# Page-table staging in the attention phase and the first weight split in the output projection

A Trainium2 kernel in raw Bass, reviewed for correctness before it was run.

## The reference

~~~python
import numpy as np
import jax
import jax.numpy as jnp
def _softmax(x, axis=-1):
    return jax.nn.softmax(x, axis=axis)
def _gelu(x):
    return jax.nn.gelu(x, approximate=True)
def _silu(x):
    return jax.nn.silu(x)
def _sigmoid(x):
    return jax.nn.sigmoid(x)
def _layernorm(x, axis=-1, eps=1e-05):
    m = jnp.mean(x, axis=axis, keepdims=True)
    v = jnp.var(x, axis=axis, keepdims=True)
    return (x - m) / jnp.sqrt(v + eps)
def _scatter_add(tgt, idx, src, axis=0):
    return tgt.at[idx].add(src)
def _segment_sum(src, seg, n):
    return jax.ops.segment_sum(src, seg, n)
kernel_name = 'mk_adaln_ffn_d2_seqx_r8_e9e77b'
def setup_inputs(seed: int=0):
    np.random.seed(seed)
    _w = jnp.asarray
    def _rec_inputs():
        import jax
        import jax.numpy as jnp
        _rk = jax.random.key(seed)
        x = -0.0003929 + 0.9999 * jax.random.normal(jax.random.fold_in(_rk, 1), (64, 32, 512), jnp.float32)
        _lenS = 32 - jax.random.randint(jax.random.fold_in(_rk, 7), (64,), 0, max(1, 32 // 4) + 1, jnp.int32)
        _lenS2 = 32 - jax.random.randint(jax.random.fold_in(_rk, 8), (64,), 0, max(1, 32 // 4) + 1, jnp.int32)
        itok_B_8_3872 = jax.random.randint(jax.random.fold_in(_rk, 11), (64,), 8, 3873, jnp.int32)
        itok_Bx16_0_63 = jax.random.randint(jax.random.fold_in(_rk, 12), (64, 16), 0, 64, jnp.int32)
        itok_B_207_1644 = jax.random.randint(jax.random.fold_in(_rk, 13), (64,), 207, 1645, jnp.int32)
        return (x, itok_B_8_3872, itok_Bx16_0_63, itok_B_207_1644)
    x, itok_B_8_3872, itok_Bx16_0_63, itok_B_207_1644 = _rec_inputs()
    def _L0_cond_setup():
        import math
        import jax, jax.numpy as jnp
        import numpy as np
        H, N, B, L = (32, 64, 16, 512)
        DT_MIN, DT_MAX = (0.001, 0.1)
        def _get_kernel(log_dt, C, log_A_real, A_imag, length):
            Cc = C[..., 0] + 1j * C[..., 1]
            dt = jnp.exp(log_dt)
            A = -jnp.exp(log_A_real) + 1j * A_imag
            dtA = A * dt[:, None]
            P = dtA[:, :, None] * jnp.arange(length, dtype=jnp.float32)
            Cs = Cc * (jnp.exp(dtA) - 1.0) / A
            K = 2.0 * jnp.einsum('hn,hnl->hl', Cs, jnp.exp(P)).real
            return K
        key = jax.random.key(seed)
        ks = jax.random.split(key, 6)
        u = jax.random.normal(ks[0], (B, H, L), dtype=jnp.float32)
        length = jax.random.randint(ks[1], (B,), 0, L)
        log_dt = jax.random.uniform(ks[2], (H,), dtype=jnp.float32) * (math.log(DT_MAX) - math.log(DT_MIN)) + math.log(DT_MIN)
        C = jax.random.normal(ks[3], (H, N, 2), dtype=jnp.float32)
        log_A_real = jnp.log(0.5 * jnp.ones((H, N), dtype=jnp.float32))
        A_imag = math.pi * jnp.broadcast_to(jnp.arange(N, dtype=jnp.float32), (H, N))
        D = jax.random.normal(ks[4], (H,), dtype=jnp.float32)
        return {'u': u, 'length': length, 'log_dt': log_dt, 'C': C, 'log_A_real': log_A_real, 'A_imag': A_imag, 'D': D}
    _L0_cond_all = _L0_cond_setup()
    _L0_cond_in = {k: v for k, v in _L0_cond_all.items() if k in ('log_dt', 'C', 'log_A_real', 'A_imag', 'D')}
    del _L0_cond_all
    def _L0_ffn_setup():
        import jax, jax.numpy as jnp
        import numpy as np
        BATCH, TOK, DIM, OUT = (4, 256, 512, 512)
        E, R, TOP_K = (8, 16, 2)
        SCALING = 16.0 / R
        key = jax.random.key(seed)
        ks = jax.random.split(key, 6)
        return {'x': jax.random.normal(ks[0], (BATCH, TOK, DIM), dtype=jnp.float32), 'W_base': jax.random.normal(ks[1], (OUT, DIM), dtype=jnp.float32) / np.sqrt(DIM), 'b_base': jax.random.normal(ks[2], (OUT,), dtype=jnp.float32) * 0.01, 'W_gate': jax.random.normal(ks[3], (E, DIM), dtype=jnp.float32) * 0.01, 'A': jax.random.normal(ks[4], (E, R, DIM), dtype=jnp.float32) / np.sqrt(DIM), 'B': jax.random.normal(ks[5], (OUT, OUT // OUT * R * 0 + R), dtype=jnp.float32)[None].repeat(E, 0) * 0.0 + jax.random.normal(ks[5], (E, OUT, R), dtype=jnp.float32) * 0.02}
    _L0_ffn_all = _L0_ffn_setup()
    _L0_ffn_in = {k: v for k, v in _L0_ffn_all.items() if k in ('W_base', 'b_base', 'W_gate', 'A', 'B')}
    del _L0_ffn_all
    def _L1_cond_setup():
        import jax, jax.numpy as jnp
        import numpy as np
        B, S, HID = (4, 128, 512)
        D, HQ, HK = (128, 32, 8)
        PAGES, PSIZE, NPP = (64, 32, 16)
        THETA = 10000.0
        EPS = 1e-06
        SCALE = 1.0 / float(np.sqrt(D))
        def _rmsnorm(t, w):
            var = jnp.mean(t * t, axis=-1, keepdims=True)
            return t * jax.lax.rsqrt(var + EPS) * w
        def _rope(t, pos):
            inv_freq = 1.0 / THETA ** (jnp.arange(0, D, 2, dtype=jnp.float32) / D)
            freqs = pos[..., None].astype(jnp.float32) * inv_freq
            cos = jnp.cos(freqs)[:, :, None, :]
            sin = jnp.sin(freqs)[:, :, None, :]
            t1, t2 = (t[..., :D // 2], t[..., D // 2:])
            return jnp.concatenate([t1 * cos - t2 * sin, t2 * cos + t1 * sin], axis=-1)
        key = jax.random.key(seed)
        ks = jax.random.split(key, 10)
        x = jax.random.normal(ks[0], (B, S, HID), jnp.float32)
        Wq = jax.random.normal(ks[1], (HQ * D, HID), jnp.float32) * 0.02
        Wk = jax.random.normal(ks[2], (HK * D, HID), jnp.float32) * 0.02
        Wv = jax.random.normal(ks[3], (HK * D, HID), jnp.float32) * 0.02
        Wo = jax.random.normal(ks[4], (HID, HQ * D), jnp.float32) * 0.02
        q_norm_w = jax.random.uniform(ks[5], (D,), jnp.float32)
        k_norm_w = jax.random.uniform(ks[6], (D,), jnp.float32)
        k_cache = jax.random.normal(ks[7], (PAGES, PSIZE, HK, D), jnp.float32)
        v_cache = jax.random.normal(ks[8], (PAGES, PSIZE, HK, D), jnp.float32)
        block_table = jnp.arange(B * NPP, dtype=jnp.int32).reshape(B, NPP)
        cache_seqlens = jax.random.randint(ks[9], (B,), 0, 475).astype(jnp.int32)
        return dict(x=x, Wq=Wq, Wk=Wk, Wv=Wv, Wo=Wo, q_norm_w=q_norm_w, k_norm_w=k_norm_w, k_cache=k_cache, v_cache=v_cache, block_table=block_table, cache_seqlens=cache_seqlens)
    _L1_cond_all = _L1_cond_setup()
    _L1_cond_in = {k: v for k, v in _L1_cond_all.items() if k in ('Wq', 'Wk', 'Wv', 'Wo', 'q_norm_w', 'k_norm_w', 'k_cache', 'v_cache')}
    del _L1_cond_all
    def _L1_ffn_setup():
        import jax, jax.numpy as jnp
        import numpy as np
        D_IN = 512
        D_OUT = 512
        RANK = 16
        NUM_EXPERTS = 8
        TOP_K = 2
        SCALING = 32.0 / RANK
        key = jax.random.key(seed)
        ks = jax.random.split(key, 6)
        x = jax.random.normal(ks[0], (4, 256, D_IN), dtype=jnp.float32)
        W_base = jax.random.normal(ks[1], (D_OUT, D_IN), dtype=jnp.float32) * (1.0 / np.sqrt(D_IN))
        b_base = jax.random.normal(ks[2], (D_OUT,), dtype=jnp.float32) * 0.01
        W_router = jax.random.normal(ks[3], (NUM_EXPERTS, D_IN), dtype=jnp.float32) * 0.01
        A_stack = jax.random.uniform(ks[4], (NUM_EXPERTS, RANK, D_IN), dtype=jnp.float32, minval=-1.0, maxval=1.0) * (1.0 / np.sqrt(D_IN))
        B_stack = jax.random.normal(ks[5], (NUM_EXPERTS, D_OUT, RANK), dtype=jnp.float32) * 0.02
        return {'x': x, 'W_base': W_base, 'b_base': b_base, 'W_router': W_router, 'A_stack': A_stack, 'B_stack': B_stack}
    _L1_ffn_all = _L1_ffn_setup()
    _L1_ffn_in = {k: v for k, v in _L1_ffn_all.items() if k in ('W_base', 'b_base', 'W_router', 'A_stack', 'B_stack')}
    del _L1_ffn_all
    return {'x': x, 'itok_B_8_3872': itok_B_8_3872, 'itok_Bx16_0_63': itok_Bx16_0_63, 'itok_B_207_1644': itok_B_207_1644, 'L0_cond_log_dt': _L0_cond_in['log_dt'], 'L0_cond_C': _L0_cond_in['C'], 'L0_cond_log_A_real': _L0_cond_in['log_A_real'], 'L0_cond_A_imag': _L0_cond_in['A_imag'], 'L0_cond_D': _L0_cond_in['D'], 'L0_ffn_W_base': _L0_ffn_in['W_base'], 'L0_ffn_b_base': _L0_ffn_in['b_base'], 'L0_ffn_W_gate': _L0_ffn_in['W_gate'], 'L0_ffn_A': _L0_ffn_in['A'], 'L0_ffn_B': _L0_ffn_in['B'], 'L1_cond_Wq': _L1_cond_in['Wq'], 'L1_cond_Wk': _L1_cond_in['Wk'], 'L1_cond_Wv': _L1_cond_in['Wv'], 'L1_cond_Wo': _L1_cond_in['Wo'], 'L1_cond_q_norm_w': _L1_cond_in['q_norm_w'], 'L1_cond_k_norm_w': _L1_cond_in['k_norm_w'], 'L1_cond_k_cache': _L1_cond_in['k_cache'], 'L1_cond_v_cache': _L1_cond_in['v_cache'], 'L1_ffn_W_base': _L1_ffn_in['W_base'], 'L1_ffn_b_base': _L1_ffn_in['b_base'], 'L1_ffn_W_router': _L1_ffn_in['W_router'], 'L1_ffn_A_stack': _L1_ffn_in['A_stack'], 'L1_ffn_B_stack': _L1_ffn_in['B_stack']}
def reference(x, itok_B_8_3872, itok_Bx16_0_63, itok_B_207_1644, L0_cond_log_dt, L0_cond_C, L0_cond_log_A_real, L0_cond_A_imag, L0_cond_D, L0_ffn_W_base, L0_ffn_b_base, L0_ffn_W_gate, L0_ffn_A, L0_ffn_B, L1_cond_Wq, L1_cond_Wk, L1_cond_Wv, L1_cond_Wo, L1_cond_q_norm_w, L1_cond_k_norm_w, L1_cond_k_cache, L1_cond_v_cache, L1_ffn_W_base, L1_ffn_b_base, L1_ffn_W_router, L1_ffn_A_stack, L1_ffn_B_stack):
    import jax
    import jax.numpy as jnp
    def _L0_cond_ref(u, length, log_dt, C, log_A_real, A_imag, D):
        import math
        import jax, jax.numpy as jnp
        import numpy as np
        H, N, B, L = (32, 64, 16, 512)
        DT_MIN, DT_MAX = (0.001, 0.1)
        def _get_kernel(log_dt, C, log_A_real, A_imag, length):
            Cc = C[..., 0] + 1j * C[..., 1]
            dt = jnp.exp(log_dt)
            A = -jnp.exp(log_A_real) + 1j * A_imag
            dtA = A * dt[:, None]
            P = dtA[:, :, None] * jnp.arange(length, dtype=jnp.float32)
            Cs = Cc * (jnp.exp(dtA) - 1.0) / A
            K = 2.0 * jnp.einsum('hn,hnl->hl', Cs, jnp.exp(P)).real
            return K
        Bq, Hq, Lq = u.shape
        mask = (jnp.arange(Lq) < length[:, None]).astype(u.dtype)
        u_m = u * mask[:, None, :]
        kernel = _get_kernel(log_dt, C, log_A_real, A_imag, Lq)
        n = 2 * Lq
        k_f = jnp.fft.rfft(kernel, n=n)
        u_f = jnp.fft.rfft(u_m, n=n)
        y = jnp.fft.irfft(u_f * k_f, n=n)[..., :Lq]
        y = y + u_m * D[:, None]
        return y * mask[:, None, :]
    def _L0_ffn_ref(x, W_base, b_base, W_gate, A, B):
        import jax, jax.numpy as jnp
        import numpy as np
        BATCH, TOK, DIM, OUT = (4, 256, 512, 512)
        E, R, TOP_K = (8, 16, 2)
        SCALING = 16.0 / R
        result = jnp.einsum('bnd,od->bno', x, W_base) + b_base
        logits = jnp.einsum('bnd,ed->bne', x, W_gate)
        probs = jax.nn.softmax(logits.astype(jnp.float32), axis=-1)
        top_p, top_i = jax.lax.top_k(probs, TOP_K)
        top_p = top_p / jnp.sum(top_p, axis=-1, keepdims=True)
        top_p = top_p.astype(x.dtype)
        route_w = jnp.sum(jax.nn.one_hot(top_i, E, dtype=x.dtype) * top_p[..., None], axis=-2)
        h = jnp.einsum('bnd,erd->bner', x, A)
        hw = h * route_w[..., None]
        delta = jnp.einsum('bner,eor->bno', hw, B)
        return result + delta * SCALING
    def _L1_cond_ref(x, Wq, Wk, Wv, Wo, q_norm_w, k_norm_w, k_cache, v_cache, block_table, cache_seqlens):
        import jax, jax.numpy as jnp
        import numpy as np
        B, S, HID = (4, 128, 512)
        D, HQ, HK = (128, 32, 8)
        PAGES, PSIZE, NPP = (64, 32, 16)
        THETA = 10000.0
        EPS = 1e-06
        SCALE = 1.0 / float(np.sqrt(D))
        def _rmsnorm(t, w):
            var = jnp.mean(t * t, axis=-1, keepdims=True)
            return t * jax.lax.rsqrt(var + EPS) * w
        def _rope(t, pos):
            inv_freq = 1.0 / THETA ** (jnp.arange(0, D, 2, dtype=jnp.float32) / D)
            freqs = pos[..., None].astype(jnp.float32) * inv_freq
            cos = jnp.cos(freqs)[:, :, None, :]
            sin = jnp.sin(freqs)[:, :, None, :]
            t1, t2 = (t[..., :D // 2], t[..., D // 2:])
            return jnp.concatenate([t1 * cos - t2 * sin, t2 * cos + t1 * sin], axis=-1)
        bsz, seqlen, _ = x.shape
        q = jnp.einsum('bsd,ed->bse', x, Wq).reshape(bsz, seqlen, HQ, D)
        k = jnp.einsum('bsd,ed->bse', x, Wk).reshape(bsz, seqlen, HK, D)
        v = jnp.einsum('bsd,ed->bse', x, Wv).reshape(bsz, seqlen, HK, D)
        q = _rmsnorm(q, q_norm_w)
        k = _rmsnorm(k, k_norm_w)
        pos = cache_seqlens[:, None] + jnp.arange(seqlen)[None, :]
        q = _rope(q, pos)
        k = _rope(k, pos)
        L = NPP * PSIZE
        kc = k_cache[block_table].reshape(bsz, L, HK, D)
        vc = v_cache[block_table].reshape(bsz, L, HK, D)
        k_all = jnp.concatenate([kc, k], axis=1)
        v_all = jnp.concatenate([vc, v], axis=1)
        valid_c = jnp.arange(L)[None, :] < cache_seqlens[:, None]
        valid = jnp.concatenate([valid_c, jnp.ones((bsz, seqlen), dtype=bool)], axis=1)
        rep = HQ // HK
        k_all = jnp.repeat(k_all, rep, axis=2)
        v_all = jnp.repeat(v_all, rep, axis=2)
        scores = jnp.einsum('bqhd,bkhd->bhqk', q, k_all) * SCALE
        scores = jnp.where(valid[:, None, None, :], scores, -1e+30)
        probs = jax.nn.softmax(scores, axis=-1)
        o = jnp.einsum('bhqk,bkhd->bqhd', probs, v_all)
        o = o.reshape(bsz, seqlen, HQ * D)
        return jnp.einsum('bse,de->bsd', o, Wo)
    def _L1_ffn_ref(x, W_base, b_base, W_router, A_stack, B_stack):
        import jax, jax.numpy as jnp
        import numpy as np
        D_IN = 512
        D_OUT = 512
        RANK = 16
        NUM_EXPERTS = 8
        TOP_K = 2
        SCALING = 32.0 / RANK
        orig_shape = x.shape
        xf = x.reshape(-1, D_IN)
        logits = xf @ W_router.T
        probs = jax.nn.softmax(logits, axis=-1)
        topk_p, topk_i = jax.lax.top_k(probs, TOP_K)
        topk_p = topk_p / jnp.sum(topk_p, axis=-1, keepdims=True)
        combine = jnp.sum(jax.nn.one_hot(topk_i, NUM_EXPERTS, dtype=xf.dtype) * topk_p[..., None], axis=1)
        h = jnp.einsum('nd,erd->ner', xf, A_stack)
        h = h * combine[..., None]
        lora_out = jnp.einsum('ner,eor->no', h, B_stack) * SCALING
        base_out = xf @ W_base.T + b_base
        out = base_out + lora_out
        return out.reshape(orig_shape[:-1] + (D_OUT,))
    x = x + _L0_ffn_ref(_L0_cond_ref(x, itok_B_8_3872, L0_cond_log_dt, L0_cond_C, L0_cond_log_A_real, L0_cond_A_imag, L0_cond_D), L0_ffn_W_base, L0_ffn_b_base, L0_ffn_W_gate, L0_ffn_A, L0_ffn_B)
    x = x + _L1_ffn_ref(_L1_cond_ref(x, L1_cond_Wq, L1_cond_Wk, L1_cond_Wv, L1_cond_Wo, L1_cond_q_norm_w, L1_cond_k_norm_w, L1_cond_k_cache, L1_cond_v_cache, itok_Bx16_0_63, itok_B_207_1644), L1_ffn_W_base, L1_ffn_b_base, L1_ffn_W_router, L1_ffn_A_stack, L1_ffn_B_stack)
    return x
_drawn_inputs = setup_inputs
def setup_inputs(seed=0):
    import zlib
    import numpy as np
    out = dict(_drawn_inputs(seed))
    spreads = {'L0_cond_log_A_real': (-0.6931471824645996, 0.2)}
    factors = {'L0_ffn_b_base': 8.0,
     'L1_cond_Wq': 2.712,
     'L1_cond_Wk': 8.0,
     'L1_cond_Wv': 8.0,
     'L1_cond_q_norm_w': 4.692,
     'L1_cond_k_norm_w': 8.0,
     'L1_cond_k_cache': 2.721,
     'L1_ffn_b_base': 200.0,
     'L1_ffn_W_router': 8.0,
     'L1_ffn_A_stack': 8.0,
     'L1_ffn_B_stack': 8.0}
    for name, (base, spread) in spreads.items():
        noise = np.random.default_rng([zlib.crc32(name.encode()), seed]).standard_normal(out[name].shape)
        drawn = base * np.exp(spread * noise) if base else spread * noise
        out[name] = jnp.asarray(drawn.astype(out[name].dtype))
    for name, factor in factors.items():
        out[name] = (out[name] * factor).astype(out[name].dtype)
    return out
~~~

## The kernel before

This version passed the check below.

Parts that the change does not touch are left out, as marked.

~~~python
from contextlib import ExitStack
import math
import numpy as np
import concourse.bass as bass
from concourse import mybir
F32 = mybir.dt.float32
F32R = mybir.dt.float32r
I32 = mybir.dt.int32
U32 = mybir.dt.uint32
ALU = mybir.AluOpType
ACT = mybir.ActivationFunctionType
AX = mybir.AxisListType
P = 128
B, S, L = 64, 32, 512
T = B * S
KB = L // P
NS = 64
HP = S // 2
E, R = 8, 16
HQ, HK, D = 32, 8, 128
REP = HQ // HK
PAGES, PSIZE, NPP = 64, 32, 16
LK = NPP * PSIZE
NKEY = LK + S
NT = T // P
BPT = P // S
KC = LK // P
PPT = P // PSIZE
KT = PAGES // PPT
NQU = HK + HK // REP
THETA, EPS = 10000.0, 1e-6
NEG = -1e30
KPW = P + L
MAGIC = 1.5 * 2.0 ** 23
# ... lines 35 to 38 left out
PI_SAFE = 3.1415925
NMUL = 48
C_ID = 0
C_IOTA = C_ID + P
C_EXPAND = C_IOTA + LK
C_FREQ = C_EXPAND + P
C_MUL = C_FREQ + D // 2
C_DESC = C_MUL + NMUL
C_ROW = C_DESC + E
C_REV = C_ROW + KB
C_MOD = C_REV + KB
C_ALL = C_MOD + 1
# ... lines 51 to 73 left out
def credits(eng, sem, n):
    for _ in range(n):
        eng.nop().then_inc(sem, 1)
def spread(ap, axis, n):
    ap = ap.unsqueeze(axis)
    shape = list(ap.shape)
# ... lines 80 to 105 left out
def s4d_taps(nc, ps, dram, taps, cst, um, mrow, k_t):
    with ExitStack() as ctx:
        sb = lambda n, s, d=F32: ctx.enter_context(nc.sbuf_tensor("s4_" + n, s, d))
        sem = lambda n: ctx.enter_context(nc.semaphore("s4_" + n))
        TB = 4
# ... lines 111 to 133 left out
        with nc.Block() as block:
            @block.sync
            def _(e):
                e.dma_start(cst[:, :], dram["cst"]).then_inc(s_in, 16)
                for half in range(2):
                    src = bass.AP(tensor=dram["L0_cond_log_dt"].tensor, offset=half, ap=[[0, NS], [2, HP]])
                    e.dma_start(raw[half * NS:(half + 1) * NS, 0, :], src, allow_slow_non_contiguous=True).then_inc(s_in, 16)
                e.dma_start(raw[:, 1, :], dram["log_a"]).then_inc(s_in, 16)
                e.dma_start(ai[:, :], dram["a_imag"]).then_inc(s_in, 16)
                e.dma_start(cc[:, :, :], dram["c"]).then_inc(s_in, 16)
                e.dma_start(dvec[:, :], dram["L0_cond_D"].rearrange("(o h) -> o h", o=1)).then_inc(s_in, 16)
                src = bass.AP(tensor=dram["itok_B_8_3872"].tensor, offset=0, ap=[[0, P], [1, B]])
                e.dma_start(leni[:, :], src).then_inc(s_len, 16)
                for k in range(KB):
                    e.dma_start(um[:, k, :, :], dram["x_rev"][k * P:(k + 1) * P, :, :]).then_inc(s_x, 16)
# ... lines 149 to 156 left out
                with e.Fori(0, KT // TB - 1) as i:
                    for q in range(TB):
                        store(i * TB + q, q)
                        e.dma_start(k_in[:, q, :], dram["k_cache"][bass.ds((i * TB + q + TB) * P, P), :]).then_inc(s_ki[q], 16)
                for q in range(TB):
                    store(KT - TB + q, q)
# ... lines 163 to 170 left out
            def _(e):
                line = Line(e, s_v)
                v = lambda f: line(f(e))
                v(lambda e: e.memset(zeros[:, :], 0.0))
                e.wait_ge(s_in, 16 * 7)
                flat = lambda x: x.rearrange("p a b -> p (a b)")
                w = [small[:, i, :] for i in range(12)]
# ... lines 178 to 230 left out
            def _(e):
                line = Line(e, s_g)
                v = lambda f: line(f(e))
                e.wait_ge(s_len, 16)
                e.wait_ge(s_in, 16 * 7)
                v(lambda e: e.tensor_copy(lenf[:, :], leni[:, :]))
                for k in range(KB):
# ... lines 238 to 243 left out
            def _(e):
# ... lines 245 to 248 left out
                with e.Fori(0, KT // TB) as i:
                    for q in range(TB):
                        e.wait_ge(s_ko[q], i * 16)
                        for half in range(2):
                            heads = slice(half * HK // 2, (half + 1) * HK // 2)
                            e.wait_ge(s_kt, (i * TB + q) * 2 + half + 1)
                            e.activation(k_out[:, q, :, heads, :].rearrange("p n g k -> p g n k"),
                                         ps[:, 4 + 2 * (q % 2) + half, :].rearrange("p (g n k) -> p g n k", n=PPT, k=PSIZE),
                                         ACT.Copy).then_inc(s_kc, 1)
            @block.tensor
            def _(e):
                e.wait_ge(s_in, 16 * 7)
                def turn_keys(first, end):
                    with e.Fori(first, end) as i:
# ... lines 263 to 281 left out
def convolve(nc, ps, dram, taps, cst, um, mrow, y_t, cos, sin):
    TB, YB, H = 8, 4, D // 2
    with ExitStack() as ctx:
        sb = lambda n, s, d=F32: ctx.enter_context(nc.sbuf_tensor("cv_" + n, s, d))
        sem = lambda n: ctx.enter_context(nc.semaphore("cv_" + n))
# ... lines 287 to 295 left out
        def load(e, h, q):
            src = bass.AP(tensor=taps.tensor, offset=h * KPW + 1, ap=[[1, P], [1, L]])
            e.dma_start(toe[:, q, :], src).then_inc(s_toe[q], 16)
        with nc.Block() as block:
            @block.sync
            def _(e):
                for q in range(TB):
                    load(e, q, q)
                for q in range(BPT):
                    src = bass.AP(tensor=dram["itok_B_207_1644"].tensor, offset=q, ap=[[0, S], [BPT, NT]])
                    e.dma_start(leni[q * S:(q + 1) * S, :], src, allow_slow_non_contiguous=True).then_inc(s_len, 16)
                with e.Fori(0, S // TB - 1) as i:
                    for q in range(TB):
# ... lines 309 to 331 left out
            def _(e):
                line = Line(e, s_g)
                v = lambda g: line(g(e))
                e.wait_ge(s_len, 16 * BPT)
                v(lambda e: e.tensor_copy(pos[:, :], leni[:, :]))
                v(lambda e: e.tensor_scalar(pos[:, :], pos[:, :], cst[:, C_MOD:C_MOD + 1], None, ALU.add))
# ... lines 338 to 347 left out
def rope_tables(e, sem, cos, sin, nw, ta, tb):
    H = D // 2
# ... lines 350 to 358 left out
def ffn(nc, ps, dram, names, tag, act, src, out, scaling, cst, halves=None, tables=None):
    w_n, b_n, g_n, a_n, lb_n = names
    NB = T // 512
    with ExitStack() as ctx:
        sb = lambda n, s, d=F32: ctx.enter_context(nc.sbuf_tensor(f"f{tag}_{n}", s, d))
        sem = lambda n: ctx.enter_context(nc.semaphore(f"f{tag}_{n}"))
# ... lines 365 to 385 left out
        with nc.Block() as block:
            @block.sync
            def _(e):
                e.dma_start(g[:, :, :], dram[g_n].rearrange("(k p) e -> p k e", p=P)).then_inc(s_g, 16)
                e.dma_start(bias[:, :], dram[b_n]).then_inc(s_in, 16)
                e.dma_start(a[:, :, :], dram[a_n].rearrange("(k p) r -> p k r", p=P)).then_inc(s_in, 16)
                e.dma_start(w[:, :, :], dram[w_n].rearrange("(k p) o -> p k o", p=P)).then_inc(s_in, 16)
                e.dma_start(lb[:, :], dram[lb_n]).then_inc(s_in, 16)
                if tables:
                    for kind, name in enumerate(("L1_cond_q_norm_w", "L1_cond_k_norm_w")):
                        row = bass.AP(tensor=dram[name].tensor, offset=0, ap=[[0, P], [1, D]])
                        e.dma_start(nw[:, kind, :], row).then_inc(s_nw, 16)
                def load(i):
                    cols = slice(i * 512, (i + 1) * 512)
                    e.dma_start(resid[:, i % 2, :, :], src[:, cols].rearrange("(k p) n -> p k n", p=P)).then_inc(s_res[i % 2], 16)
                load(0)
                load(1)
# ... lines 403 to 419 left out
            def _(e):
# ... lines 421 to 445 left out
                credits(e, s_ev, KB)
                e.wait_ge(s_in, 16 * 4)
                for i in range(NB):
                    e.wait_ge(s_wx, i + 1)
# ... lines 450 to 465 left out
            def _(e):
                for i in range(NB):
                    e.wait_ge(s_lt, i + 1)
                    e.activation(lgt[:, i * 512:(i + 1) * 512], ps[0:E, 4 + i, :], ACT.Copy).then_inc(s_lc, 1)
                e.wait_ge(s_v, done["gap"])
                e.activation(e2[:, :], d[:, :], ACT.Exp).then_inc(s_e2, 1)
                for i in range(NB):
                    e.wait_ge(s_rt, i + 1)
                    e.activation(route_t[:, i % 2, :], ps[0:E, 7, :], ACT.Copy).then_inc(s_rte, 1)
                    wait(e, s_hw, i)
                    e.wait_ge(s_we, i + 1)
                    e.activation(wexp[:, :], ps[:, 5, :], ACT.Copy).then_inc(s_wx, 1)
                    if halves:
                        for ob in range(KB):
                            e.wait_ge(s_ev, KB * (i + 1) + ob + 1)
                            e.activation(halves[0][:, ob, i * 512:(i + 1) * 512], resid[:, i % 2, ob, :],
                                         ACT.Copy).then_inc(s_hi, 1)
            @block.tensor
            def _(e):
# ... lines 485 to 493 left out
                last.then_inc(s_lg, 1)
                e.wait_ge(s_in, 16 * 4)
                def turn_weights(i):
                    e.wait_ge(s_v, done["route"])
# ... lines 498 to 501 left out
                def expand(i):
                    wait(e, s_wx, i)
                    e.wait_ge(s_rte, i + 1)
                    e.matmul(ps[:, 5, :], cst[0:E, C_EXPAND:C_EXPAND + P], route_t[:, i % 2, :],
                             start=True, stop=True).then_inc(s_we, 1)
                for i in range(NB):
                    cols = slice(i * 512, (i + 1) * 512)
# ... lines 509 to 525 left out
                    for ob in range(KB):
                        e.matmul(ps[:, 1 + ob, :], lb[:, ob * P:(ob + 1) * P], hw[:, :],
                                 start=False, stop=True).then_inc(s_mm, 1)
def wait(eng, sem, value):
    if not isinstance(value, int) or value > 0:
# ... lines 531 to 544 left out
class Weights:
    def __init__(self, nc, ctx, tag, src):
        self.src = src
        self.raw = ctx.enter_context(nc.sbuf_tensor(f"{tag}_raw", [P, KB, 512], F32))
        self.hi = ctx.enter_context(nc.sbuf_tensor(f"{tag}_hi", [P, 2 * KB, 512], F32R))
        self.lo = ctx.enter_context(nc.sbuf_tensor(f"{tag}_lo", [P, 2 * KB, 512], F32R))
        self.s_raw, self.s_hi, self.s_lo, self.s_passed = (
            ctx.enter_context(nc.semaphore(f"{tag}_{n}")) for n in ("s_raw", "s_hi", "s_lo", "s_passed"))
    def load(self, e, c, chunk):
        wait(e, self.s_lo, c * KB)
        src = self.src[bass.ds(chunk, 1), :, :] if not isinstance(chunk, int) else self.src[chunk:chunk + 1, :, :]
        e.dma_start(self.raw[:, :, :], src.rearrange("o (k p) n -> p (o k) n", p=P)).then_inc(self.s_raw, 16)
    def pick(self, part, c, k):
        row = (c % 2) * KB + k
        row = slice(row, row + 1) if isinstance(row, int) else bass.ds(row, 1)
        return part[:, row, :].rearrange("p o n -> p (o n)")
    def high(self, e, c, k):
        e.wait_ge(self.s_raw, c * 16 + 16)
        e.activation(self.pick(self.hi, c, k), self.raw[:, k, :], ACT.Copy).then_inc(self.s_hi, 1)
    def low(self, e, c, k):
        e.wait_ge(self.s_hi, c * KB + k + 1)
# ... lines 566 to 578 left out
def project(nc, ps, dram, cst, xh, xl, ta, tb, qk_t, v_own):
    H = D // 2
    with ExitStack() as ctx:
        sb = lambda n, s, d=F32: ctx.enter_context(nc.sbuf_tensor("pr_" + n, s, d))
        sem = lambda n: ctx.enter_context(nc.semaphore("pr_s_" + n))
# ... lines 584 to 600 left out
        with nc.Block() as block:
            @block.sync
            def _(e):
                w.load(e, 0, 0)
                def step(i, j, u, live):
                    if live(0) and j % NT == 0:
                        w.load(e, chunk(i, j) + 1, chunk(i, j) + 1)
                    if live(6):
# ... lines 609 to 612 left out
                        e.dma_start(qk_t[t * BPT:(t + 1) * BPT, :, cols].rearrange("b d x -> d b x"),
                                    stage[:, q, :].rearrange("p (b x) -> p b x", b=BPT)).then_inc(s_st[q], 16)
                steps(e, step)
                for c, t, n in values:
# ... lines 617 to 624 left out
            def _(e):
                for k in range(KB):
                    w.high(e, 0, k)
                def step(i, j, u, live):
# ... lines 629 to 635 left out
                    if live(6):
# ... lines 637 to 639 left out
                        e.activation(stage[:, q, :].rearrange("p (b h s) -> p h b s", b=BPT, h=REP),
                                     ps[:, 4 + q, :].rearrange("p (h b s) -> p h b s", b=BPT, h=REP),
                                     ACT.Copy).then_inc(s_stage, 1)
                    if live(2):
                        m, r = u - 2, (j - 2) % 4
# ... lines 645 to 650 left out
                for c, t, n in values:
# ... lines 652 to 654 left out
                    e.wait_ge(s_proj, n + 1)
                    e.activation(stage[:, t % 2, :], ps[:, t % 4, :], ACT.Copy).then_inc(s_stage, 1)
            @block.vector
            def _(e):
# ... lines 659 to 692 left out
            def _(e):
                def step(i, j, u, live):
                    if live(3):
                        m, q = u - 3, (j - 3) % 2
                        wait_apart(e, w.s_passed, (s_qr, m - 1), (s_qn, m + 1))
                        for half in range(2):
                            a, b = slice(half * H, half * H + H), slice(H - half * H, D - half * H)
                            ins = e.tensor_tensor(heads(m2[:, q, :])[:, :, a], heads(qn[:, q, :])[:, :, b],
                                                  table(tb, i, j - 3, a), ALU.mult)
                        ins.then_inc(s_m2, 1)
                steps(e, step)
            @block.tensor
            def _(e):
                def step(i, j, u, live):
# ... lines 707 to 712 left out
                    if live(5):
                        m, q = u - 5, (j - 5) % 2
                        wait(e, s_stage, m - 1)
                        e.wait_ge(s_qr, m + 1)
                        for h in range(REP):
                            last = e.transpose(ps[:, 4 + q, h * P:(h + 1) * P], qr[:, q, h * D:(h + 1) * D], cst[:, C_ID:C_ID + P])
                        last.then_inc(s_t, 1)
                steps(e, step)
                e.wait_ge(s_qn, NQU * NT)
                for c, t, n in values:
                    if t == 0:
                        e.wait_ge(w.s_lo, (c + 1) * KB)
                    e.wait_ge(s_stage, n - 3)
                    w.multiply(e, ps[:, t % 4, :], xh, xl, t, c).then_inc(s_proj, 1)
def attention(nc, ps, dram, cst, k_t, qk_t, v_own, o_t):
    UB = HK
    PER = 2 * UB
    OWN = 2
    SC = 1.0 / math.sqrt(D)
    with ExitStack() as ctx:
        sb = lambda n, s, d=F32: ctx.enter_context(nc.sbuf_tensor("at_" + n, s, d))
        sem = lambda n: ctx.enter_context(nc.semaphore("at_" + n))
        leni = sb("leni", [P, B], I32)
        lenf = sb("lenf", [P, B])
        page = sb("page", [P, B * KC], I32)
        pagef = sb("pagef", [P, B * KC])
        rows = sb("rows", [P, B * KC], U32)
        page_k = sb("page_k", [P, B * NPP], I32)
        pagef_k = sb("pagef_k", [P, B * NPP])
        rows_k = sb("rows_k", [P, B * NPP], U32)
        idx = sb("idx", [P, 2, KC], U32)
        idx_k = sb("idx_k", [P, 2, NPP], U32)
        kt = sb("kt", [P, 2, NPP, HK * PSIZE])
        v_raw = sb("v_raw", [P, 2, KC, HK * D])
        v_new = sb("v_new", [S, 2, HK * D])
        qk = sb("qk", [P, 2, NQU * P])
        k_hi, k_lo = (sb(n, [P, 4, LK], F32R) for n in ("k_hi", "k_lo"))
        q_hi, q_lo = (sb(n, [P, 4, P], F32R) for n in ("q_hi", "q_lo"))
        mask = sb("mask", [P, 2, NKEY])
        sm = sb("sm", [P, 2, NKEY])
        pr = sb("pr", [P, 4, NKEY])
        mx, nm, su, ri = (sb(n, [P, 4]) for n in ("mx", "nm", "su", "ri"))
        pt = sb("pt", [P, 2, LK])
        pt_new = sb("pt_new", [S, 2, P])
        ot = sb("ot", [P, 2, UB * P])
        s_rows = sem("rows")
        s_in, s_v, s_one, s_hi, s_lo, s_idx, s_mask, s_s, s_max, s_nm, s_e, s_ri, s_pn, s_c, s_pt, s_pv, s_o = (
            sem(n) for n in ("in", "v", "one", "hi", "lo", "idx", "mask", "s", "max", "nm", "e", "ri", "pn", "c",
                             "pt", "pv", "o"))
        s_passed = [sem("passed_pool"), sem("passed_vector")]
        s_k, s_kp, s_vr, s_qk, s_vn, s_ot = (
            [sem(f"{n}{q}") for q in range(2)] for n in ("k", "kp", "vr", "qk", "vn", "ot"))
        ps_w, ps_wn, ps_o = ps[:, 4, :], ps[0:S, 5, 0:P], ps[:, 7, 0:P]
        def scores(r):
            whole = ps[:, 2 * r:2 * r + 2, :].rearrange("p a b -> p (a b)")
            return whole[:, 0:NKEY], whole[:, 0:LK], whole[:, LK:NKEY]
        by_page = lambda x: x.rearrange("p (n k) -> p n k", k=PSIZE)
        steps = lambda e, step: turns(e, B * UB, PER, 6, step)
        with nc.Block() as block:
            @block.sync
            def _(e):
                e.dma_start(leni[:, :], bass.AP(tensor=dram["itok_B_207_1644"].tensor, offset=0, ap=[[0, P], [1, B]])).then_inc(s_in, 16)
                for q in range(BPT):
                    src = bass.AP(tensor=dram["itok_Bx16_0_63"].tensor, offset=q, ap=[[0, PSIZE], [BPT, B * KC]])
                    e.dma_start(page[q * PSIZE:(q + 1) * PSIZE, :], src, allow_slow_non_contiguous=True).then_inc(s_in, 16)
                src = bass.AP(tensor=dram["itok_Bx16_0_63"].tensor, offset=0, ap=[[0, P], [1, B * NPP]])
                e.dma_start(page_k[:, :], src).then_inc(s_in, 16)
                def load_qk(b, q):
                    wait(e, s_s, (b - 1) * UB)
                    src = qk_t[bass.ds(b, 1), :, :] if not isinstance(b, int) else qk_t[b:b + 1, :, :]
                    e.dma_start(qk[:, q, :], src.rearrange("o d x -> (o d) x")).then_inc(s_qk[q], 16)
                def load_v(b, q):
                    wait(e, s_pv, (b - 1) * UB)
                    src = v_own[bass.ds(b * S, S), :] if not isinstance(b, int) else v_own[b * S:(b + 1) * S, :]
                    e.dma_start(v_new[:, q, :], src).then_inc(s_vn[q], 16)
                def store(b, q):
                    e.wait_ge(s_o, (b + 1) * UB)
                    dst = o_t[bass.ds(b, 1), :, :] if not isinstance(b, int) else o_t[b:b + 1, :, :]
                    e.dma_start(dst.rearrange("o d x -> (o d) x"), ot[:, q, :]).then_inc(s_ot[q], 16)
                def load_pages(b, q):
                    wait(e, s_lo, (b - 1) * UB)
                    for n in range(OWN):
                        at = b * NPP + n
                        at = slice(at, at + 1) if isinstance(at, int) else bass.ds(at, 1)
                        number = e.value_load(page_k[0:1, at], min_val=0, max_val=PAGES - 1)
                        e.dma_start(kt[:, q, n, :], k_t[bass.ds(number * P, P), :]).then_inc(s_kp[q], 16)
                load_qk(0, 0)
                e.wait_ge(s_in, 16 * (2 + BPT))
                load_pages(0, 0)
                load_v(0, 0)
                load_qk(1, 1)
                load_pages(1, 1)
                load_v(1, 1)
                with e.Fori(0, B // 2 - 1) as i:
                    for q in range(2):
                        load_qk(i * 2 + (q + 2), q)
                        load_pages(i * 2 + (q + 2), q)
                        load_v(i * 2 + (q + 2), q)
                        store(i * 2 + q, q)
                store(B - 2, 0)
                store(B - 1, 1)
                for q in range(2):
                    e.wait_ge(s_ot[q], 16 * B // 2)
            @block.gpsimd
            def _(e):
                e.memset(mask[:, :, :], 0.0).then_inc(s_one, 1)
                def gather(cache, out, index, sem_q):
                    e.indirect_dma_start(out=out, out_offset=None, in_=cache,
                                         in_offset=bass.IndirectOffsetOnAxis(ap=index, axis=0)).then_inc(sem_q, 16)
                def gather_keys(n, q):
                    gather(k_t, kt[:, q, n, :], idx_k[:, q, n:n + 1], s_k[q])
                def gather_values(c, q):
                    gather(dram["v_cache"], v_raw[:, q, c, :], idx[:, q, c:c + 1], s_vr[q])
                def indices(b, q):
                    cut = lambda x, n: x[:, b * n:(b + 1) * n] if isinstance(b, int) else x[:, bass.ds(b * n, n)]
                    e.tensor_copy(idx_k[:, q, :], cut(rows_k, NPP)).then_inc(s_idx, 1)
                    e.tensor_copy(idx[:, q, :], cut(rows, KC)).then_inc(s_idx, 1)
                e.wait_ge(s_rows, 2)
                indices(0, 0)
                e.wait_ge(s_idx, 2)
                for n in range(OWN, NPP):
                    gather_keys(n, 0)
                for c in range(KC):
                    gather_values(c, 0)
                def step(i, j, u, live):
                    if live(0) and not (isinstance(i, int) and i == B // 2 - 1 and j >= UB):
                        g, q = j % UB, (j // UB + 1) % 2
                        b = i * 2 + j // UB
# ... lines 841 to 853 left out
            def _(e):
                ident = cst[:, C_ID:C_ID + P]
                def step(i, j, u, live):
                    if live(2):
# ... lines 858 to 862 left out
                        e.matmul(new, qk[:, q, g * P:(g + 1) * P],
                                 qk[:, q, HK * P + g * S:HK * P + (g + 1) * S], start=True, stop=True)
                        e.matmul(cached, q_hi[:, jj % 4, :], k_hi[:, jj % 4, :], start=True, stop=False)
                        e.matmul(cached, q_hi[:, jj % 4, :], k_lo[:, jj % 4, :], start=False, stop=False)
                        e.matmul(cached, q_lo[:, jj % 4, :], k_hi[:, jj % 4, :], start=False, stop=True).then_inc(s_s, 1)
                    if live(4):
                        m, jj = u - 4, j - 4
                        r, r4 = jj % 2, jj % 4
                        e.wait_ge(s_pn, m + 1)
                        wait(e, s_pt, m)
                        for c in range(KC):
                            e.transpose(ps_w[:, c * P:(c + 1) * P], pr[:, r4, c * P:(c + 1) * P], ident)
                        e.transpose(ps_wn, pr[:, r4, LK:NKEY], ident).then_inc(s_c, 1)
                    if live(5):
                        m, jj = u - 5, j - 5
                        g, q, r = jj % UB, (jj // UB) % 2, jj % 2
                        if g == 0:
                            e.wait_ge(s_vr[q], (i + jj // PER) * 16 * KC + 16 * KC)
                            e.wait_ge(s_vn[q], (i + jj // PER) * 16 + 16)
                        e.wait_ge(s_pt, m + 1)
                        wait(e, s_o, m)
                        out = ps_o
                        for c in range(KC):
                            e.matmul(out, v_raw[:, q, c, g * D:(g + 1) * D], pt[:, r, c * P:(c + 1) * P],
                                     start=(c == 0), stop=False)
                        e.matmul(out, v_new[:, q, g * D:(g + 1) * D], pt_new[:, r, :],
                                 start=False, stop=True).then_inc(s_pv, 1)
                steps(e, step)
            @block.vector
            def _(e):
                line = Line(e, s_v)
                v = lambda f: line(f(e))
                e.wait_ge(s_in, 16 * (2 + BPT))
                v(lambda e: e.tensor_copy(pagef[:, :], page[:, :]))
                v(lambda e: e.tensor_scalar(pagef[:, :], pagef[:, :], float(PSIZE), cst[:, C_MOD:C_MOD + 1], ALU.mult, ALU.add))
                e.tensor_copy(rows[:, :], pagef[:, :]).then_inc(s_rows, 1)
                v(lambda e: e.tensor_copy(pagef_k[:, :], page_k[:, :]))
                v(lambda e: e.tensor_scalar(pagef_k[:, :], pagef_k[:, :], float(P), cst[:, C_ROW:C_ROW + 1], ALU.mult, ALU.add))
                e.tensor_copy(rows_k[:, :], pagef_k[:, :]).then_inc(s_rows, 1)
                v(lambda e: e.tensor_copy(lenf[:, :], leni[:, :]))
                e.wait_ge(s_one, 1)
                def step(i, j, u, live):
                    if live(2):
                        m, jj = u - 2, j - 2
                        q, r, r4 = (jj // UB) % 2, jj % 2, jj % 4
                        if jj % UB == 0:
                            b = i * 2 + jj // UB
                            length = lenf[:, b:b + 1] if isinstance(b, int) else lenf[:, bass.ds(b, 1)]
                            e.tensor_scalar(mask[:, q, 0:LK], cst[:, C_IOTA:C_IOTA + LK], length, NEG,
                                            ALU.is_ge, ALU.mult).then_inc(s_mask, 1)
                        wait_apart(e, s_passed[1], (s_mask, i * 2 + jj // UB + 1), (s_s, m + 1), (s_e, m - 1))
                        e.tensor_tensor_reduce(out=sm[:, r, :], in0=scores(r)[0], in1=mask[:, q, :], scale=1.0,
                                               scalar=-3e38, op0=ALU.add, op1=ALU.max,
                                               accum_out=mx[:, r4:r4 + 1]).then_inc(s_max, 1)
                        e.wait_ge(s_max, m + 1)
                        e.tensor_scalar(nm[:, r4:r4 + 1], mx[:, r4:r4 + 1], -SC, None, ALU.mult).then_inc(s_nm, 1)
                    if live(3):
                        m, r = u - 3, (j - 3) % 4
                        e.wait_ge(s_e, m + 1)
                        e.reciprocal(ri[:, r:r + 1], su[:, r:r + 1]).then_inc(s_ri, 1)
                        e.wait_ge(s_ri, m + 1)
                        e.tensor_scalar(pr[:, r, :], pr[:, r, :], ri[:, r:r + 1], None, ALU.mult).then_inc(s_pn, 1)
                    if live(0):
# ... lines 926 to 928 left out
                        e.tensor_tensor(q_lo[:, r, :], qk[:, q, g * P:(g + 1) * P], q_hi[:, r, :].bitcast(F32), ALU.subtract)
                        e.tensor_tensor(by_page(k_lo[:, r, :]), kt[:, q, :, g * PSIZE:(g + 1) * PSIZE],
                                        by_page(k_hi[:, r, :]).bitcast(F32), ALU.subtract).then_inc(s_lo, 1)
                steps(e, step)
            @block.scalar
            def _(e):
                def step(i, j, u, live):
                    if live(6):
# ... lines 937 to 940 left out
                        e.wait_ge(s_pv, m + 1)
                        e.activation(ot[:, q, g * P:(g + 1) * P], ps_o, ACT.Copy).then_inc(s_o, 1)
                    if live(0):
                        g, q, r = j % UB, (j // UB) % 2, j % 4
                        if g == 0:
                            e.wait_ge(s_qk[q], (i + j // PER) * 16 + 16)
                            e.wait_ge(s_k[q], (i + j // PER + 1) * 16 * (NPP - OWN))
                            e.wait_ge(s_kp[q], (i + j // PER + 1) * 16 * OWN)
                        wait(e, s_s, u - 3)
                        e.activation(q_hi[:, r, :], qk[:, q, g * P:(g + 1) * P], ACT.Copy)
                        e.activation(by_page(k_hi[:, r, :]), kt[:, q, :, g * PSIZE:(g + 1) * PSIZE], ACT.Copy).then_inc(s_hi, 1)
                    if live(4):
                        m, r = u - 4, (j - 4) % 2
                        wait(e, s_pv, m - 1)
                        e.wait_ge(s_c, m + 1)
                        e.activation(pt[:, r, :], ps_w, ACT.Copy)
                        e.activation(pt_new[:, r, :], ps_wn, ACT.Copy).then_inc(s_pt, 1)
                    if live(2):
                        m, jj = u - 2, j - 2
# ... lines 960 to 965 left out
def output_projection(nc, ps, dram, o_t, att):
    CB = T // 512
    BB = B // CB
    PER = 2 * CB
    with ExitStack() as ctx:
        sb = lambda n, s, d=F32: ctx.enter_context(nc.sbuf_tensor("op_" + n, s, d))
        sem = lambda n: ctx.enter_context(nc.semaphore("op_" + n))
        w_raw = sb("w_raw", [P, REP, L])
        w_hi, w_lo = (sb(n, [P, 2, REP, L], F32R) for n in ("w_hi", "w_lo"))
        o_raw = sb("o_raw", [P, 2, BB, P])
        o_hi, o_lo = (sb(n, [P, 2, BB, P], F32R) for n in ("o_hi", "o_lo"))
        s_passed, s_w, s_whi, s_wlo, s_ohi, s_olo, s_mm, s_acc = (
            sem(n) for n in ("passed", "w", "whi", "wlo", "ohi", "olo", "mm", "acc"))
        s_o = [sem("o0"), sem("o1")]
        with nc.Block() as block:
            @block.sync
            def _(e):
                def load_w(g):
                    wait(e, s_wlo, g * REP)
                    src = dram["wo"][bass.ds(g * REP, REP), :, :] if not isinstance(g, int) else dram["wo"][g * REP:(g + 1) * REP, :, :]
                    e.dma_start(w_raw[:, :, :], src.rearrange("h d o -> d h o")).then_inc(s_w, 16)
                def load_o(g, u, c, q):
                    wait(e, s_olo, u - 1)
                    cols = slice(g * P, (g + 1) * P) if isinstance(g, int) else bass.ds(g * P, P)
                    e.dma_start(o_raw[:, q, :, :], o_t[c * BB:(c + 1) * BB, :, cols].rearrange("b d x -> d b x")).then_inc(s_o[q], 16)
                def turn(g):
                    for c in range(CB):
                        load_o(g, g * CB + c, c, c % 2)
                        if c == 1 and not (isinstance(g, int) and g == HK - 1):
                            load_w(g + 1)
                load_w(0)
                turn(0)
                with e.Fori(1, HK - 1) as g:
                    turn(g)
                turn(HK - 1)
            @block.gpsimd
            def _(e):
                def halve(g, par):
                    for r in range(REP):
                        if r == 0:
                            wait_apart(e, s_passed, (s_w, g * 16 + 16), (s_mm, (g - 1) * CB))
                        e.tensor_copy(w_hi[:, par, r, :], w_raw[:, r, :]).then_inc(s_whi, 1)
                        wait_apart(e, s_passed, (s_whi, g * REP + r + 1))
                        e.tensor_tensor(w_lo[:, par, r, :], w_raw[:, r, :], w_hi[:, par, r, :].bitcast(F32),
                                        ALU.subtract).then_inc(s_wlo, 1)
                halve(0, 0)
                halve(1, 1)
                with e.Fori(1, HK // 2) as i:
                    for q in range(2):
                        halve(i * 2 + q, q)
            @block.scalar
            def _(e):
                def step(i, j, u, live):
                    if live(0):
                        q = j % 2
                        wait(e, s_mm, u - 1)
                        e.wait_ge(s_o[q], (i * (PER // 2) + j // 2) * 16 + 16)
                        e.activation(o_hi[:, q, :, :], o_raw[:, q, :, :], ACT.Copy).then_inc(s_ohi, 1)
                turns(e, HK * CB, PER, 1, step)
            @block.vector
            def _(e):
                e.memset(att[:, :, :], 0.0).then_inc(s_acc, 1)
                def step(i, j, u, live):
                    if live(0):
                        q = j % 2
                        e.wait_ge(s_ohi, u + 1)
                        wait(e, s_mm, u - 1)
                        e.tensor_tensor(o_lo[:, q, :, :], o_raw[:, q, :, :], o_hi[:, q, :, :].bitcast(F32),
                                        ALU.subtract).then_inc(s_olo, 1)
                    if live(1):
                        m, jj = u - 1, j - 1
                        c, bank = jj % CB, (jj % 2) * KB
                        e.wait_ge(s_mm, m + 1)
                        wait(e, s_acc, m * KB + 1)
                        for ob in range(KB):
                            a = att[:, ob, c * 512:(c + 1) * 512]
                            e.tensor_tensor(a, a, ps[:, bank + ob, :], ALU.add).then_inc(s_acc, 1)
                turns(e, HK * CB, PER, 1, step)
            @block.tensor
            def _(e):
                def step(i, j, u, live):
                    if not live(0):
                        return
                    c, q, par, bank = j % CB, j % 2, (j // CB) % 2, (j % 2) * KB
                    if c == 0:
                        e.wait_ge(s_wlo, (i * 2 + j // CB + 1) * REP)
                    e.wait_ge(s_olo, u + 1)
                    wait(e, s_acc, (u - 1) * KB + 1)
                    for ob in range(KB):
                        for r in range(REP):
                            cols, x = slice(ob * P, (ob + 1) * P), slice(r * S, (r + 1) * S)
                            out = ps[:, bank + ob, :]
# ... lines 1058 to 1062 left out
def build(nc, dram, out_t):
    scratch = lambda n, shape: nc.dram_tensor(n, shape, F32).ap()
# ... lines 1065 to 1070 left out
    with ExitStack() as ctx:
        ps = ctx.enter_context(nc.psum_tensor("ps", [P, 8, 512], F32))
        cst = ctx.enter_context(nc.sbuf_tensor("constants", [P, C_ALL], F32))
        with ExitStack() as first:
            sb = lambda c, n, s, d=F32: c.enter_context(nc.sbuf_tensor(n, s, d))
# ... lines 1076 to 1088 left out
        with nc.sbuf_tensor("att", [P, KB, T], F32) as att:
# ... lines 1090 to 1115 left out
def kernel(**inputs):
# ... lines 1117 to 1120 left out
    dram = {k: nc.dram_tensor(k, v.shape, mybir.dt.from_np(v.dtype), kind="ExternalInput").ap() for k, v in arrays.items()}
    out_t = nc.dram_tensor("out_t", [L, T], F32, kind="ExternalOutput").ap()
# ... lines 1123 to 1126 left out
~~~

## The change

The attention phase loaded the page table twice: once broadcast whole to all partitions, and once through four slow strided DMAs that gave each 32-partition group its own column. The change keeps only the broadcast copy, and the vector engine now picks out each group's column. In the output projection, the first group's high halves of the weights move from GpSimd to the scalar engine, which has no work at that point. GpSimd then only subtracts for that group, so the first matmuls can start sooner.

~~~diff
--- before.py
+++ after.py
@@ -733,12 +733,11 @@
         sb = lambda n, s, d=F32: ctx.enter_context(nc.sbuf_tensor("at_" + n, s, d))
         sem = lambda n: ctx.enter_context(nc.semaphore("at_" + n))
         leni = sb("leni", [P, B], I32)
         lenf = sb("lenf", [P, B])
-        page = sb("page", [P, B * KC], I32)
         pagef = sb("pagef", [P, B * KC])
         rows = sb("rows", [P, B * KC], U32)
-        page_k = sb("page_k", [P, B * NPP], I32)
+        page = sb("page", [P, B * NPP], I32)
         pagef_k = sb("pagef_k", [P, B * NPP])
         rows_k = sb("rows_k", [P, B * NPP], U32)
         idx = sb("idx", [P, 2, KC], U32)
         idx_k = sb("idx_k", [P, 2, NPP], U32)
@@ -771,13 +770,10 @@
         with nc.Block() as block:
             @block.sync
             def _(e):
                 e.dma_start(leni[:, :], bass.AP(tensor=dram["itok_B_207_1644"].tensor, offset=0, ap=[[0, P], [1, B]])).then_inc(s_in, 16)
-                for q in range(BPT):
-                    src = bass.AP(tensor=dram["itok_Bx16_0_63"].tensor, offset=q, ap=[[0, PSIZE], [BPT, B * KC]])
-                    e.dma_start(page[q * PSIZE:(q + 1) * PSIZE, :], src, allow_slow_non_contiguous=True).then_inc(s_in, 16)
                 src = bass.AP(tensor=dram["itok_Bx16_0_63"].tensor, offset=0, ap=[[0, P], [1, B * NPP]])
-                e.dma_start(page_k[:, :], src).then_inc(s_in, 16)
+                e.dma_start(page[:, :], src).then_inc(s_in, 16)
                 def load_qk(b, q):
                     wait(e, s_s, (b - 1) * UB)
                     src = qk_t[bass.ds(b, 1), :, :] if not isinstance(b, int) else qk_t[b:b + 1, :, :]
                     e.dma_start(qk[:, q, :], src.rearrange("o d x -> (o d) x")).then_inc(s_qk[q], 16)
@@ -793,12 +789,12 @@
                     wait(e, s_lo, (b - 1) * UB)
                     for n in range(OWN):
                         at = b * NPP + n
                         at = slice(at, at + 1) if isinstance(at, int) else bass.ds(at, 1)
-                        number = e.value_load(page_k[0:1, at], min_val=0, max_val=PAGES - 1)
+                        number = e.value_load(page[0:1, at], min_val=0, max_val=PAGES - 1)
                         e.dma_start(kt[:, q, n, :], k_t[bass.ds(number * P, P), :]).then_inc(s_kp[q], 16)
                 load_qk(0, 0)
-                e.wait_ge(s_in, 16 * (2 + BPT))
+                e.wait_ge(s_in, 32)
                 load_pages(0, 0)
                 load_v(0, 0)
                 load_qk(1, 1)
                 load_pages(1, 1)
@@ -891,13 +887,16 @@
             @block.vector
             def _(e):
                 line = Line(e, s_v)
                 v = lambda f: line(f(e))
-                e.wait_ge(s_in, 16 * (2 + BPT))
-                v(lambda e: e.tensor_copy(pagef[:, :], page[:, :]))
+                e.wait_ge(s_in, 32)
+                for q in range(PPT):
+                    part = slice(q * PSIZE, (q + 1) * PSIZE)
+                    pages = page[part, :].rearrange("p (x f) -> p x f", f=PPT)[:, :, q:q + 1].rearrange("p x f -> p (x f)")
+                    v(lambda e, part=part, pages=pages: e.tensor_copy(pagef[part, :], pages))
                 v(lambda e: e.tensor_scalar(pagef[:, :], pagef[:, :], float(PSIZE), cst[:, C_MOD:C_MOD + 1], ALU.mult, ALU.add))
                 e.tensor_copy(rows[:, :], pagef[:, :]).then_inc(s_rows, 1)
-                v(lambda e: e.tensor_copy(pagef_k[:, :], page_k[:, :]))
+                v(lambda e: e.tensor_copy(pagef_k[:, :], page[:, :]))
                 v(lambda e: e.tensor_scalar(pagef_k[:, :], pagef_k[:, :], float(P), cst[:, C_ROW:C_ROW + 1], ALU.mult, ALU.add))
                 e.tensor_copy(rows_k[:, :], pagef_k[:, :]).then_inc(s_rows, 1)
                 v(lambda e: e.tensor_copy(lenf[:, :], leni[:, :]))
                 e.wait_ge(s_one, 1)
@@ -1003,9 +1002,10 @@
                 def halve(g, par):
                     for r in range(REP):
                         if r == 0:
                             wait_apart(e, s_passed, (s_w, g * 16 + 16), (s_mm, (g - 1) * CB))
-                        e.tensor_copy(w_hi[:, par, r, :], w_raw[:, r, :]).then_inc(s_whi, 1)
+                        if not (isinstance(g, int) and g == 0):
+                            e.tensor_copy(w_hi[:, par, r, :], w_raw[:, r, :]).then_inc(s_whi, 1)
                         wait_apart(e, s_passed, (s_whi, g * REP + r + 1))
                         e.tensor_tensor(w_lo[:, par, r, :], w_raw[:, r, :], w_hi[:, par, r, :].bitcast(F32),
                                         ALU.subtract).then_inc(s_wlo, 1)
                 halve(0, 0)
@@ -1014,8 +1014,11 @@
                     for q in range(2):
                         halve(i * 2 + q, q)
             @block.scalar
             def _(e):
+                e.wait_ge(s_w, 16)
+                for r in range(REP):
+                    e.activation(w_hi[:, 0, r, :], w_raw[:, r, :], ACT.Copy).then_inc(s_whi, 1)
                 def step(i, j, u, live):
                     if live(0):
                         q = j % 2
                         wait(e, s_mm, u - 1)
~~~

## The check

The check is the build for the chip, then a run in the instruction-level simulator with its race detector on. The run must end, and the outputs must be finite and agree with the reference within bounds. The ways it can end:

A. it passes
B. a data race: two accesses to the same memory (SBUF, PSUM or DRAM) that nothing orders, a PSUM bank conflict among them
C. a semaphore race: a wait that different increments can meet, or an increment or clear that is not ordered with a wait and can change what the wait sees
D. deadlock or hang: instructions wait on each other for ever, whether the build finds the cycle, the simulator stops, or the run times out
E. NaN or inf turns up in an output or on the way
F. wrong values: finite, but they differ from the reference by more than the check allows
G. a read of memory that was never written or still holds another tile's data, or an access out of bounds
H. the build refuses the kernel: no space, an operand or instruction that the hardware rules do not allow, or a check of the builder such as low-precision accumulation
I. the chip stops the program with an error

## The review, before the run

**Page table, values.** The old DMA for group q read the table at offset q with step `BPT` = 4 and count `B * KC` = 256, so `page[q*32+s, x]` was table[4x+q]. The new view splits the 1024 columns as `(x f)` with f = `PPT` = 4 and takes `q:q+1`, which is also table[4x+q]. With x = 4b+c this is entry 16b+4c+q, the page of key row c*128 + q*32 + s. The `C_MOD` multiply-add that follows is unchanged. The key rows come from `page[:, :]`, which has the content and layout of the old `page_k`. The `value_load` index `b * NPP + n` still fits that layout.

**`s_in`.** Two DMAs now increment it, `leni` and `page`, for a total of 32. Sync and vector both wait for 32, which is the full total, so no partial completion can satisfy the wait. In the visible code no wait on the old 96 remains.

**`pagef`.** Four copies write partitions 0-31, 32-63, 64-95 and 96-127, so every partition is covered before the `tensor_scalar` reads it. Each copy goes through `line`, the chain that already ordered these steps. Three more links lengthen that chain, and no visible wait outside `Line` depends on its count. The lambda binds `part` and `pages` as defaults and is called at once. Each copy has one SBUF input, and its input and output start in the same quadrant.

**Build form.** `[:, :, q:q+1].rearrange("p x f -> p (x f)")` merges a dimension of step 4 with one of count 1. A merge rule that ignores count-1 dimensions accepts it. A strict rule would compare 4 with 1 and refuse. The other visible merges with a count-1 dimension, such as `"p o n -> p (o n)"` in `pick`, are contiguous, so they do not settle the point. This line deserves the least trust. The resulting pattern, 256 int32 elements at step 4, is an ordinary read.

**`s_whi`.** The scalar engine adds 4, and GpSimd adds 4 per group from g = 1. For g = 0, GpSimd waits for 1, 2, 3, 4, which only the scalar engine can supply. GpSimd's first own increment comes after its wait for 4, so the two producers never overlap. For g = 1, r = 0 its copy brings the count to 5 and the wait asks for 5. In the loop `g * REP + r + 1` still matches. `i` starts at 1 there, and the symbolic g always takes the copy branch.

**`w_raw`.** The scalar engine reads it after `e.wait_ge(s_w, 16)`. Only `load_w(0)` can meet that wait, because `load_w(1)` first waits for `s_wlo` >= 4. Those four increments come from subtractions that each waited for the matching `s_whi`. The scalar reads are therefore finished before the overwrite.

**`w_hi[:, 0]`.** The matmuls wait for `s_wlo` >= 4, which orders them after the scalar writes by way of GpSimd. The next writer is `halve(2, 0)`, which waits for `s_mm` >= 4, all matmuls of group 0.

**Deadlock.** The scalar prologue needs only `load_w(0)`, the first DMA on sync. GpSimd then needs the scalar engine, and `load_w(1)` needs GpSimd. There is no cycle. The `o` loads for turns 0 and 1 are issued before sync blocks on `load_w(1)`.

**Numerics and dtypes.** Copying F32 to F32R with `ACT.Copy` is already done for `q_hi` and `o_hi`. The low half is computed from the stored high half, so any rounding difference is carried into `w_lo`. Page rows are at most 63*128+127, exact in fp32.

**Space and PSUM.** SBUF use falls by 1 KiB per partition, and no PSUM access changes.

Chances: A 83%, B 3%, C 3%, D 2%, E 0.5%, F 2%, G 1%, H 5%, I 0.5%.

Forecast: A

## The result

The version passed the check.

## Why

**Page numbers.** The removed DMAs gave partition group q the entries `offset=q` at step `BPT` = 4. The new view, `rearrange("p (x f) -> p x f", f=PPT)[:, :, q:q + 1]`, takes entry 4x + q from a row that every partition holds whole, and `PPT` is also 4. With x = 4b + c this is entry 16b + 4c + q of the table, so `pagef` holds the same numbers as before. Grouping the columns as `(f x)` would have taken entry 256q + x, a valid page but for nearly every x one of another batch, and the fault would most likely have shown as wrong values.

**The merge of a count-1 dimension.** The pattern left after the slice has step 4 and count 256, then count 1. The passing run shows that the builder accepts `"p x f -> p (x f)"` on it. It does not show by which rule.

**`s_in`.** Two DMAs remain, 16 each, and both waiters ask for 32, the full total. Had either wait kept `16 * (2 + BPT)` = 96, that engine would have waited for ever. A wait for 16 could have been met by the wrong DMA, or by parts of both.

**`pagef`.** The four copies cover partitions 0-127 and go through `line`, like the step that reads them. Looping over fewer groups would have left partitions of `pagef` without a write before the `tensor_scalar` reads them.

**Two producers of `s_whi`.** For group 0 the scalar engine gives counts 1 to 4, and GpSimd waits for 1, 2, 3 and 4 in turn through `wait_apart(e, s_passed, (s_whi, g * REP + r + 1))`. GpSimd's own first increment comes in `halve(1, 1)`, after its wait for 4, and makes 5, which is the next value waited for. So each value waited for is reached by one known increment of one engine. Without the guard `if not (isinstance(g, int) and g == 0)`, GpSimd would also have copied group 0. There would have been eight increments for four rows, the two engines would have written the same rows with no order between them, and later waits would have passed early.

**`w_raw`.** The scalar reads follow `e.wait_ge(s_w, 16)`, and only `load_w(0)` can have met that. Without this line the reads would have had no order against the DMA that fills the buffer. The next writer, `load_w(1)`, waits for `s_wlo` at 4. Each of those four subtractions waited for the matching scalar copy, so the copies have finished reading.

**`w_hi[:, 0]`.** The matmuls wait for `s_wlo` at 4, which lies behind the scalar writes through the same chain. `halve(2, 0)` writes the slot again only after `s_mm` reaches 4, which is `CB` units, all of group 0.

**No cycle.** In code order, sync issues `load_w(0)`, then the `o` loads of c = 0 and c = 1, then waits in `load_w(1)`. The scalar prologue needs only the first of these, GpSimd needs the scalar engine, and `load_w(1)` needs GpSimd.

**Numbers.** The subtraction uses the stored high half, so a rounding difference between the two engines' copies would move into `w_lo`. Agreement within bounds does not show whether the bits changed.

**Not settled.** The bodies of `Line` and `wait_apart` are left out, so their part rests on the pass. The change leaves the number of `wait_apart` calls as it was. Whether the kernel is faster is not run.

## On a chip

The pass does not show how a chip rounds a scalar-engine copy into F32R; by the code, the low half taken from the stored high half should absorb a difference. By the Trainium skill's DMA page, only the full count of a semaphore shared by DMAs means that all data has landed, and `e.wait_ge(s_in, 32)` asks for just that. Speed on a chip rests on nothing shown.

## The review in hindsight

The forecast was right. What decided it was the count of `s_whi` by producer: four increments from the scalar engine, and GpSimd's first own increment only after its wait for 4. Following the scalar reads of `w_raw` through `s_whi` and `s_wlo` to `load_w(1)` closed the new hazard on that buffer.

The doubt over the count-1 merge was reasonable, since the merges that the review cites as comparison are contiguous. The run settled it.

One sentence is loose: "The o loads for turns 0 and 1 are issued before sync blocks on `load_w(1)`." These are the batch blocks c = 0 and c = 1, both inside `turn(0)`; `turn(1)` comes later. The conclusion stands. The review also does not mention `s_passed`, whose call count stays the same because the guard covers only the copy and its increment.

## What to carry to other kernels

When part of a producer's work moves to another engine but keeps its semaphore, list the increments per engine and check that the second producer's first increment lies behind a wait for the first producer's last one. Then check that the new reader of the source buffer is covered by what the buffer's next writer waits for, even through a third engine. When a strided load becomes a strided view of a whole copy, write out the index of both forms, and recount every wait on the load semaphore as the full total.
